# A change to a kernel

A Trainium2 kernel in raw Bass. Each change is traced through the code before it is run; then its result is given, and at the end why.

## The inputs

The reference program's inputs, by name, type and shape:

~~~text
L0_attn_x: float32 [8, 256, 128]
L0_attn_Wq: float32 [128, 128]
L0_attn_bq: float32 [128]
L0_attn_Wk: float32 [128, 128]
L0_attn_bk: float32 [128]
L0_attn_Wv: float32 [128, 128]
L0_attn_bv: float32 [128]
L0_attn_Wo: float32 [128, 128]
L0_attn_bo: float32 [128]
L0_ffn_gate_w: float32 [16, 128]
L0_ffn_w1: float32 [16, 128, 512]
L0_ffn_w2: float32 [16, 512, 128]
L1_attn_Wq: float32 [128, 128]
L1_attn_bq: float32 [128]
L1_attn_Wk: float32 [128, 128]
L1_attn_bk: float32 [128]
L1_attn_Wv: float32 [128, 128]
L1_attn_bv: float32 [128]
L1_attn_Wo: float32 [128, 128]
L1_attn_bo: float32 [128]
L1_ffn_W1: float32 [128, 512]
L1_ffn_b1: float32 [512]
L1_ffn_W2: float32 [512, 128]
L1_ffn_b2: float32 [128]
~~~

## The kernel

This version passes the check below. Parts that the changes do not touch are left out, as marked.

~~~python
from contextlib import ExitStack
import concourse.bass as bass
from concourse import mybir
F32 = mybir.dt.float32
BF16 = mybir.dt.bfloat16
U32 = mybir.dt.uint32
ALU = mybir.AluOpType
ACT = mybir.ActivationFunctionType
AX_X = mybir.AxisListType.X
P = 128
BATCH, SEQ, DM = 8, 256, 128
HEADS = 16
HD = DM // HEADS
HV = HD + 1
TILES = BATCH * SEQ // P
TOKENS = TILES * P
CH = 4
CHUNKS = TILES // CH
CT = CH * P
KT = SEQ // P
GROUPS = 4
JH = HEADS // GROUPS
ITERS = BATCH * GROUPS
VW = JH * HV
TOPU = 27
ROUNDS = 4
MASKED = 1024.0
SCALE = HD ** -0.5
EPS = 1e-5
NEG = -3.0e38
EXPERTS, HID = 16, 512
HC = HID // P
CAP = 160
CAPH = CAP // 2
SLOTS = EXPERTS * CAP
RING = 8
XB = 4
ER = TILES * EXPERTS
PARTS = 3
STACK = PARTS * PARTS * HD
def build(nc, x, w0, bqk0, bv0, bo0, gate, w1, w2, w5, bqk1, bv1, bo1, ffw1, ffb1, ffw2, ffb2,
          ident_d, neg_ident_d, hmask_d, cos_d, sin_d, triu_d, rev_d, spill_d, out):
    with ExitStack() as ctx:
        def sb(name, shape, dt=F32):
            return ctx.enter_context(nc.sbuf_tensor(name, shape, dt))
        def sem(name):
            return ctx.enter_context(nc.semaphore(name))
        def pair(name):
            return [sem(f"{name}0"), sem(f"{name}1")]
        dispatched = nc.dram_tensor("dispatched", (SLOTS + TOKENS, DM), F32, kind="Internal").ap()
        parts_d = nc.dram_tensor("parts_d", (BATCH, 2, PARTS, HD, HEADS * SEQ), BF16, kind="Internal").ap()
        expert_out = nc.dram_tensor("expert_out", (SLOTS, DM), F32, kind="Internal").ap()
        ident = sb("ident", [P, P])
        neg_half = sb("neg_half", [P, TILES])
        warm = sb("warm", [P, 1])
        hmask = sb("hmask", [P, HEADS])
        wqkvo = [sb("wqkvo0", [P, 4, DM]), sb("wqkvo1", [P, 6, DM])]
        bqk = [sb("bqk0_sb", [P, 2]), sb("bqk1_sb", [P, 4])]
        bv_b = [sb("bv0_sb", [P, DM]), sb("bv1_sb", [P, DM])]
        bo_b = [sb("bo0_sb", [P, DM]), sb("bo1_sb", [P, DM])]
        cos_t = sb("cos_t", [P, CT])
        sin_t = sb("sin_t", [P, CT])
        gate_sb = sb("gate_sb", [P, EXPERTS])
        triu = sb("triu", [P, P])
        zero_rows = sb("zero_rows", [P, DM])
        triu_b = sb("triu_b", [P, P], BF16)
        ones_b = sb("ones_b", [P, P], BF16)
        rev = sb("rev", [P, TILES, EXPERTS])
        spill = sb("spill", [P, TILES])
        ffw1_sb = sb("ffw1_sb", [P, HID])
        ffw2_sb = sb("ffw2_sb", [P, HC, DM])
        ffb1_sb = sb("ffb1_sb", [P, HC])
        ffb2_b = sb("ffb2_b", [P, DM])
        ring = sb("ring", [P, 2, RING * HID])
        w1_ring = ring[:, 0, :].rearrange("p (r h) -> p r h", r=RING)
        w2_ring = ring[:, 1, :].rearrange("p (r c d) -> p r c d", r=RING, c=HC)
        stack = ring[:].rearrange("p a n -> p (a n)").bitcast(BF16).rearrange("p (r n) -> p r n", n=SEQ)
        x_sb = sb("x_sb", [P, TILES, DM])
        xn_all = sb("xn_all", [P, TILES, DM])
        stats = sb("stats", [P, TILES, 6])
        ln_mv = sb("ln_mv", [P, TILES, 2])
        ln_ve = sb("ln_ve", [P, TILES])
        ln_rstd = sb("ln_rstd", [P, TILES])
        rowsT = sb("rowsT", [P, 2, CT])
        rope_t = sb("rope_t", [P, 2, 2, CT])
        qk_all = sb("qk_all", [P, 2, TOKENS])
        q_st = sb("q_st", [P, JH, SEQ])
        v_all = sb("v_all", [P, TILES, GROUPS, VW])
        v_st = sb("v_st", [P, KT, JH, 32])
        ot_sb = sb("ot_sb", [P, SEQ])
        top = sb("top", [P, 2, 4, 8 * ROUNDS])
        peak = sb("peak", [P, 2, 4])
        rest = sb("rest", [P, 4, SEQ])
        mask = sb("mask", [P, 2, 4, SEQ])
        k_st = sb("k_st", [P, JH, SEQ])
        neg_ident = sb("neg_ident", [P, P])
        row_max = sb("row_max", [P, 4, 2])
        negm = sb("negm", [P, 2, 4])
        s_sb = sb("s_sb", [P, 2, 4, SEQ])
        e_sb = sb("e_sb", [P, 2, 4, SEQ])
        pt_sb = sb("pt_sb", [P, 2, 2, KT, SEQ])
        recip = sb("recip", [P, KT, JH])
        hT = sb("hT", [P, 2, HC, CT])
        rope = [e_sb[:].rearrange("p a b n -> p (a b n)").rearrange("p (i j n) -> p i j n", i=2, j=2), rope_t]
        parts = [hT[:, s].rearrange("p c n -> p (c n)").bitcast(BF16).rearrange("p (a i n) -> p a i n", i=2, n=CT) for s in range(2)]
        left = s_sb[:, 0].rearrange("p u n -> p (u n)").rearrange("p (i n) -> p i n", i=2)
        logits = sb("logits", [P, TILES, EXPERTS])
        rt = sb("rt", [P, 4, TILES, EXPERTS])
        mask_b = sb("mask_b", [P, TILES, EXPERTS], BF16)
        rs = sb("rs", [P, 9, TILES])
        slot_idx = sb("slot_idx", [P, TILES], U32)
        back_idx = sb("back_idx", [P, TILES], U32)
        xg = sb("xg", [CAPH, 2, XB * 2, DM])
        y_sb = sb("y_sb", [CAPH, RING, 2, DM])
        ehT = sb("ehT", [P, 2, HC, CAP])
        xeT = sb("xeT", [P, 2, CAP])
        yT = sb("yT", [P, 2, CAP])
        ps = ctx.enter_context(nc.psum_tensor("ps", [P, 8, 512], F32))
        x_in = [sem(f"x_in{c}") for c in range(CHUNKS)]
        consts_in, late_in, route_in, ff_in = sem("consts_in"), sem("late_in"), sem("route_in"), sem("ff_in")
        setup_done = sem("setup_done")
        setup_dve = sem("setup_dve")
        stats_done = sem("stats_done")
        ln_step = sem("ln_step")
        rstd_done = sem("rstd_done")
        normed = sem("normed")
        bias_added = sem("bias_added")
        rows_T = sem("rows_T")
        rowsT_saved = sem("rowsT_saved")
        proj_done = pair("proj_done")
        q_saved, k_saved, v_saved = pair("q_saved"), pair("k_saved"), pair("v_saved")
        rope_in = sem("rope_in")
        rope_step_q, rope_step_k = sem("rope_step_q"), sem("rope_step_k")
        q_staged, v_staged = sem("q_staged"), pair("v_staged")
        scores_done = pair("scores_done")
        k_staged = sem("k_staged")
        top_step = sem("top_step")
        peak_done, tops_done, mask_go = sem("peak_done"), sem("tops_done"), sem("mask_go")
        masked = sem("masked")
        max_done = sem("max_done")
        neg_done = sem("neg_done")
        exp_done = sem("exp_done")
        scores_saved = sem("scores_saved")
        probs_T = pair("probs_T")
        pt_done = pair("pt_done")
        pt_done_v = sem("pt_done_v")
        pv_done = pair("pv_done")
        ot_saved = pair("ot_saved")
        ctx_T = pair("ctx_T")
        recip_done, ctx_done = pair("recip_done"), pair("ctx_done")
        out_done, res_done = pair("out_done"), pair("res_done")
        logits_done, logits_saved = sem("logits_done"), sem("logits_saved")
        rstep = sem("rstep")
        gate_exp = sem("gate_exp")
        mask_done = sem("mask_done")
        cum_done = sem("cum_done")
        slots_ready = sem("slots_ready")
        zeroed = sem("zeroed")
        scattered = sem("scattered")
        xg_in = [sem(f"xg_in{s}") for s in range(2)]
        w_in = [sem(f"w_in{r}") for r in range(RING)]
        w_again = [sem(f"w_again{r}") for r in range(RING)]
        xe_T, xeT_done = sem("xe_T"), sem("xeT_done")
        eh_done, relu_done = sem("eh_done"), sem("relu_done")
        ey_done, yT_saved = sem("ey_done"), sem("yT_saved")
        y_turned, y_saved = sem("y_turned"), sem("y_saved")
        y_out = sem("y_out")
        gathered = [sem(f"gathered{c}") for c in range(CHUNKS)]
        moe_added = sem("moe_added")
        h_done, h_saved_a, h_saved_v = sem("h_done"), sem("h_saved_a"), sem("h_saved_v")
        ff_done, added = sem("ff_done"), sem("added")
        part_made, left_made, parts_out, stack_zeroed, stack_in = (sem(n) for n in (
            "part_made", "left_made", "parts_out", "stack_zeroed", "stack_in"))
        stored = sem("stored")
        block = ctx.enter_context(nc.Block())
        ps_q, ps_k, ps_v, ps_qr, ps_kr = (ps[:, i, :] for i in range(2, 7))
        ps_down = ps[:, 3, :]
        def ps_T(m):
            return ps[:, m % 2, :]
        def ps_qkv0(c):
            own, other = c % 2, 1 - c % 2
            return [ps[:, i, :] for i in ((2, 3, 4) if c == 0 else (other, own, other))]
        def ps_out(L):
            return ps[:, 2 if L else 1, :]
        ps_logits = ps[:, 0, 0:CH * EXPERTS]
        ps_scores0 = ps[:, 2:4, :].rearrange("p a (b n) -> p (a b) n", b=KT)
        def ps_scores(hp):
            return ps[:, 2 * hp:2 * hp + 2, :].rearrange("p a (b n) -> p (a b) n", b=KT)
        ps_o = ps[:, 6, 0:SEQ]
        ps_ctx = ps[:, 7, 0:SEQ]
        def staggered(a, b):
            order = [(a, 0), (a, 1)] + [e for c in range(2, CHUNKS) for e in ((a, c), (b, c - 2))]
            return order + [(b, CHUNKS - 2), (b, CHUNKS - 1)]
        IN0 = [("qkv0", c) for c in range(CHUNKS)]
        OUT0 = [e for c in range(CHUNKS) for e in (("out0", c), ("gates", c))]
        IN1 = [("qkv1", c) for c in range(CHUNKS)]
        OUT1 = staggered("out1", "mlp")
        AT = {e: m for m, e in enumerate(IN0 + OUT0 + IN1 + OUT1)}
        LEAD = 3
        OUT_LAG = 3
        OUT_AT = [(c + 1) * ITERS // CHUNKS - 1 + OUT_LAG for c in range(CHUNKS - 1)]
        LOOPS = list(zip([LEAD] + [i + 2 for i in OUT_AT], OUT_AT + [ITERS - 1]))
        NORMS = {"qkv0": 0, "gates": 1, "qkv1": 2, "mlp": 3}
        def mask_unit(engine, hp, u):
            engine.tensor_scalar(mask[:, hp, u, :], s_sb[:, hp, u, :], top[:, hp, u, TOPU - 1:TOPU], peak[:, hp, u:u + 1],
                                 ALU.is_lt, ALU.add).then_inc(masked, 1)
        def rotate(engine, queue, c, j, step, done):
            r = rope[c % 2]
            queue.wait_ge(rope_in, 4 * c + 2 * j + 2)
            for i, f in enumerate((cos_t, sin_t)):
                engine.tensor_tensor(r[:, i, j, :], r[:, i, j, :], f[:], ALU.mult).then_inc(step, 1)
            queue.wait_ge(step, 2 * c + 2)
            engine.tensor_tensor(qk_all[:, j, c * CT:(c + 1) * CT], r[:, 0, j, :], r[:, 1, j, :], ALU.add).then_inc(done, 1)
        @block.sync
        def _(sp):
            rows = x.rearrange("b (t p) d -> p (b t) d", p=P)
            for c in range(CHUNKS):
                sp.dma_start(x_sb[:, c * CH:(c + 1) * CH, :], rows[:, c * CH:(c + 1) * CH, :]).then_inc(x_in[c], 16)
            for dst, src in ((ident[:], ident_d), (neg_ident[:], neg_ident_d), (hmask[:], hmask_d), (wqkvo[0][:], w0), (bqk[0][:], bqk0),
                             (bv_b[0][:], bv0.partition_broadcast(P)), (bo_b[0][:], bo0.partition_broadcast(P))):
                sp.dma_start(dst, src).then_inc(consts_in, 16)
            for dst, src in ((wqkvo[1][:], w5), (bqk[1][:], bqk1), (bv_b[1][:], bv1.partition_broadcast(P)),
                             (bo_b[1][:], bo1.partition_broadcast(P)), (cos_t[:], cos_d), (sin_t[:], sin_d)):
                sp.dma_start(dst, src).then_inc(late_in, 16)
            for dst, src in ((gate_sb[:], gate), (triu[:], triu_d), (rev[:], rev_d), (spill[:], spill_d)):
                sp.dma_start(dst, src).then_inc(route_in, 16)
            for dst, src in ((ffw1_sb[:], ffw1), (ffw2_sb[:], ffw2.rearrange("(c p) d -> p c d", p=P)),
                             (ffb1_sb[:], ffb1), (ffb2_b[:], ffb2.partition_broadcast(P))):
                sp.dma_start(dst, src).then_inc(ff_in, 16)
            for r in range(RING):
                sp.dma_start(w1_ring[:, r], w1[r]).then_inc(w_in[r], 16)
                sp.dma_start(w2_ring[:, r], w2[r].rearrange("(c p) d -> p c d", p=P)).then_inc(w_in[r], 16)
            sp.wait_ge(setup_dve, 2)
            sp.dma_start(dispatched[0:SLOTS, :].rearrange("(a p) d -> p a d", p=P), zero_rows[:].unsqueeze(1).to_broadcast([P, SLOTS // P, DM])).then_inc(zeroed, 16)
            sp.wait_ge(scattered, 16 * TILES)
            def load_rows(i, s):
                e0 = i * RING + s * XB
                sp.dma_start(xg[:, s], dispatched[bass.ds(e0 * CAP, XB * CAP), :].rearrange("(a p) d -> p a d", p=CAPH))\
                    .then_inc(xg_in[s], 16)
            def store_rows(i, r):
                e = i * RING + r
                sp.wait_ge(y_saved, i * RING + r + 1)
                sp.dma_start(expert_out[bass.ds(e * CAP, CAP), :].rearrange("(a p) d -> p a d", p=CAPH), y_sb[:, r])\
                    .then_inc(y_out, 16)
            load_rows(0, 0)
            load_rows(0, 1)
            for r in range(RING):
                store_rows(0, r)
                if r % XB == XB - 1:
                    load_rows(1, r // XB)
            for r in range(RING):
                store_rows(1, r)
            sp.wait_ge(stack_zeroed, 2 * RING)
            for c in range(CHUNKS):
                sp.wait_ge(part_made, PARTS * (c + 1))
                for b in (2 * c, 2 * c + 1):
                    for a in range(PARTS):
                        for i in range(2):
                            sp.dma_start(parts_d[b, i, a].rearrange("d (h t) -> h d t", h=HEADS),
                                         parts[c % 2][:, a, i, b % 2 * SEQ:(b % 2 + 1) * SEQ]).then_inc(parts_out, 16)
                    sp.wait_ge(parts_out, 16 * 2 * PARTS * (b + 1))
                    if b >= 2:
                        sp.wait_ge(scores_done[1], 2 * GROUPS * (b - 1))
                    if b:
                        sp.wait_ge(stack_in, 16 * 4 * b)
                    rows = b % 2 * 2 * HEADS
                    for a in range(PARTS):
                        sp.dma_start(stack[a * STACK // PARTS:(a + 1) * STACK // PARTS, rows:rows + HEADS, :],
                                     parts_d[b, 0, a].unsqueeze(0).to_broadcast([PARTS, HD, HEADS * SEQ])).then_inc(stack_in, 16)
                    sp.dma_start(stack[0:STACK, rows + HEADS:rows + 2 * HEADS, :],
                                 parts_d[b, 1].rearrange("a d n -> (a d) n").unsqueeze(0).to_broadcast([PARTS, PARTS * HD, HEADS * SEQ]))\
                        .then_inc(stack_in, 16)
            with sp.Fori(0, CHUNKS) as c:
                sp.wait_ge(added, c + 1)
                sp.dma_start(out.rearrange("b (t p) d -> p (b t) d", p=P)[:, bass.ds(c * CH, CH), :],
                             x_sb[:, bass.ds(c * CH, CH), :]).then_inc(stored, 16)
            sp.wait_ge(stored, 16 * CHUNKS)
        @block.gpsimd
        def _(pool):
            nc.gpsimd.memset(neg_half[:], -0.5).then_inc(setup_done, 1)
            nc.gpsimd.memset(v_st[:], 0.0).then_inc(setup_done, 1)
            nc.gpsimd.memset(v_all[:], 1.0).then_inc(setup_done, 1)
            def rstd(n, c):
                pool.wait_ge(ln_step, (CH + 1) * (n * CHUNKS + c + 1))
                if n == 0 and c == 0:
                    pool.wait_ge(setup_done, 1)
                cs = slice(c * CH, (c + 1) * CH)
                nc.gpsimd.tensor_tensor(ln_rstd[:, cs], ln_ve[:, cs], neg_half[:, cs], ALU.pow).then_inc(rstd_done, 1)
            def add_bias(n, c, bias):
                pool.wait_ge(normed, CH * (n * CHUNKS + c + 1))
                xs = x_sb[:, c * CH:(c + 1) * CH, :]
                nc.gpsimd.tensor_tensor(xs, xs, bias[:].unsqueeze(1).to_broadcast([P, CH, DM]), ALU.add).then_inc(bias_added, 1)
            def spread(dst, i, it, hp):
                b, g = it // GROUPS, it % GROUPS
                src = qk_all[:, i, bass.ds(b * SEQ, SEQ)].unsqueeze(1).to_broadcast([P, 2, SEQ])
                m = hmask[:, bass.ds(g * JH + 2 * hp, 2)].unsqueeze(2).to_broadcast([P, 2, SEQ])
                return nc.gpsimd.tensor_tensor(dst[:, 2 * hp:2 * hp + 2, :], src, m, ALU.mult)
            def stage_q(it, hp):
                if it is not first:
                    pool.wait_ge(scores_done[0], 2 * it + hp - 1)
                spread(q_st, 0, it, hp).then_inc(q_staged, 1)
            def leave(c, a):
                pool.wait_ge(part_made, PARTS * c + a + 1)
                whole = qk_all[:, :, c * CT:(c + 1) * CT] if a == 0 else left
                nc.gpsimd.tensor_tensor(left, whole, parts[c % 2][:, a], ALU.subtract).then_inc(left_made, 1)
            def stage_k(it, hp):
                if it is not first:
                    pool.wait_ge(probs_T[0], 2 * (2 * it + hp - 1))
                spread(k_st, 1, it, hp).then_inc(k_staged, 1)
            def masks(it, hp):
                n = 2 * it + hp
                pool.wait_ge(peak_done, n + 1)
                if it is not first:
                    pool.wait_ge(probs_T[0], 2 * (n - 1))
                pool.wait_ge(tops_done, 4 * n + 4)
                pool.sem_inc(mask_go, 1)
                for u in range(4):
                    mask_unit(nc.gpsimd, hp, u)
            def stage_v(L, it):
                b, g = it // GROUPS, it % GROUPS
                if it is not first:
                    pool.wait_ge(pv_done[L], 2 * it)
                nc.gpsimd.tensor_copy(
                    v_st[:, :, :, 0:HV],
                    v_all[:, bass.ds(b * KT, KT), bass.ds(g, 1), :].rearrange("p t a (j d) -> p t (a j) d", d=HV),
                ).then_inc(v_staged[L], 1)
            first = 0
            def serve0():
                pool.wait_ge(q_saved[0], 1)
                def half(it, hp, values, following):
                    if following is not None:
                        stage_q(following, hp)
                    stage_k(it, hp)
                    if values is not None and hp == 0:
                        stage_v(0, values)
                    masks(it, hp)
                def step(it):
                    half(it, 0, it - 1, it + 1)
                    half(it, 1, it - 1, it + 1)
                stage_q(first, 0)
                stage_q(first, 1)
                pool.wait_ge(k_saved[0], 1)
                pool.wait_ge(v_saved[0], CH)
                pool.wait_ge(setup_done, 3)
                for it in range(LEAD):
                    for hp in range(2):
                        n = 2 * it + hp
                        half(it, hp, it - 1 if it else None, it + 1)
                        if n + 2 < CHUNKS:
                            rstd(0, n + 2)
                        if n < CHUNKS:
                            add_bias(0, n, bo_b[0])
                pool.wait_ge(q_saved[0], CHUNKS)
                pool.wait_ge(k_saved[0], CHUNKS)
                pool.wait_ge(v_saved[0], TILES)
                for c, (start, end) in enumerate(LOOPS):
                    with pool.Fori(start, end) as it:
                        step(it)
                    if c < len(OUT_AT):
                        step(end)
                        step(end + 1)
                        rstd(1, c)
                half(ITERS - 1, 0, ITERS - 2, None)
                stage_k(ITERS - 1, 1)
                stage_v(0, ITERS - 1)
            def serve1():
                pool.wait_ge(q_saved[1], CHUNKS)
                pool.wait_ge(v_saved[1], TILES)
                stage_v(1, first)
                done = 2
                for c in range(1, CHUNKS):
                    for a in range(PARTS):
                        stage_v(1, done + a - 1)
                        if a:
                            leave(c, a - 1)
                    end = ITERS if c == CHUNKS - 1 else c * ITERS // CHUNKS
                    for t in range(c - 1, CHUNKS if c == CHUNKS - 1 else c):
                        add_bias(2, t, bo_b[1])
                    with pool.Fori(done + PARTS, end) as it:
                        stage_v(1, it - 1)
                    done = end
                stage_v(1, ITERS - 1)
            rstd(0, 0)
            rstd(0, 1)
            pool.wait_ge(consts_in, 16 * 7)
            serve0()
            rstd(1, CHUNKS - 1)
            pool.wait_ge(zeroed, 16)
            pool.wait_ge(slots_ready, 2)
            for t in range(TILES):
                pool.indirect_dma_start(dispatched[:, :], bass.IndirectOffsetOnAxis(slot_idx[:, t:t + 1], 0),
                                        xn_all[:, t, :], None).then_inc(scattered, 16)
            for r in range(RING):
                pool.wait_ge(ey_done, r + 1)
                pool.dma_start(w1_ring[:, r], w1[RING + r]).then_inc(w_again[r], 16)
                pool.dma_start(w2_ring[:, r], w2[RING + r].rearrange("(c p) d -> p c d", p=P)).then_inc(w_again[r], 16)
            pool.wait_ge(y_out, 16 * EXPERTS)
            pool.wait_ge(scattered, 16 * TILES)
            for c in range(CHUNKS + 1):
                if c < CHUNKS:
                    for t in range(c * CH, (c + 1) * CH):
                        pool.indirect_dma_start(xn_all[:, t, :], None, expert_out[:, :],
                                                bass.IndirectOffsetOnAxis(back_idx[:, t:t + 1], 0)).then_inc(gathered[c], 16)
                if c:
                    rstd(2, c - 1)
            pool.wait_ge(late_in, 16 * 6)
            for c in range(CHUNKS):
                rotate(nc.gpsimd, pool, c, 0, rope_step_q, q_saved[1])
                if c == 0:
                    for a in range(PARTS - 1):
                        leave(0, a)
            serve1()
            pool.wait_ge(ff_in, 16 * 4)
            for c in range(CHUNKS):
                rstd(3, c)
                if c:
                    add_bias(3, c - 1, ffb2_b)
            add_bias(3, CHUNKS - 1, ffb2_b)
        @block.scalar
        def _(act):
            def save_rowsT(use, c):
                m = AT[use, c]
                act.wait_ge(rows_T, m + 1)
                nc.scalar.activation(rowsT[:, m % 2, :], ps_T(m), ACT.Copy).then_inc(rowsT_saved, 1)
            def save_q(c):
                act.wait_ge(proj_done[0], 3 * c + 1)
                nc.scalar.activation(qk_all[:, 0, c * CT:(c + 1) * CT], ps_qkv0(c)[0], ACT.Identity, bias=bqk[0][:, 0:1]).then_inc(q_saved[0], 1)
            def save_rope(c):
                if c >= 2:
                    act.wait_ge(q_saved[1], c - 1)
                    act.wait_ge(k_saved[1], c - 1)
                for n, (i, j, p) in enumerate(((0, 0, ps_q), (1, 0, ps_qr), (0, 1, ps_k), (1, 1, ps_kr))):
                    act.wait_ge(proj_done[1], 5 * c + 1 + n)
                    nc.scalar.activation(rope[c % 2][:, i, j, :], p, ACT.Identity, bias=bqk[1][:, 2 * i + j:2 * i + j + 1]).then_inc(rope_in, 1)
            def part(c, a):
                if a == 0:
                    act.wait_ge(q_saved[1], c + 1)
                    act.wait_ge(k_saved[1], c + 1)
                    if c >= 2:
                        act.wait_ge(parts_out, 16 * 4 * PARTS * (c - 1))
                else:
                    act.wait_ge(left_made, (PARTS - 1) * c + a)
                whole = qk_all[:, :, c * CT:(c + 1) * CT] if a == 0 else left
                nc.scalar.activation(parts[c % 2][:, a], whole, ACT.Copy).then_inc(part_made, 1)
            def save_logits(c):
                act.wait_ge(logits_done, c + 1)
                nc.scalar.activation(logits[:, c * CH:(c + 1) * CH, :], ps_logits.rearrange("p (t e) -> p t e", e=EXPERTS),
                                     ACT.Copy).then_inc(logits_saved, 1)
            def save_hidden(c):
                for i in range(2):
                    act.wait_ge(h_done, HC * c + i + 1)
                    nc.scalar.activation(hT[:, c % 2, i, :], ps[:, 4 + i, :], ACT.Relu, bias=ffb1_sb[:, i:i + 1]).then_inc(h_saved_a, 1)
            def walk(entries):
                for (use, c), following in zip(entries, entries[1:] + [None]):
                    if following:
                        save_rowsT(*following)
                    if use == "mlp":
                        save_hidden(c)
            def exps(it, hp):
                n = 2 * it + hp
                act.wait_ge(neg_done, n + 1)
                if it is not first:
                    act.wait_ge(probs_T[1], 2 * (n - 1))
                src = ps_scores(hp)
                for u in range(4):
                    nc.scalar.activation(e_sb[:, hp, u, :], src[:, u, :], ACT.Exp,
                                         bias=negm[:, hp, u:u + 1], scale=SCALE).then_inc(exp_done, 1)
            def save_scores(it, hp):
                act.wait_ge(scores_done[0], 2 * it + hp + 1)
                if it is not first:
                    act.wait_ge(masked, 4 * (2 * it + hp - 1))
                nc.scalar.activation(s_sb[:, hp], ps_scores0, ACT.Copy).then_inc(scores_saved, 1)
            def top_exps(it, hp):
                n = 2 * it + hp
                for jj in range(2):
                    act.wait_ge(probs_T[0], 2 * n + jj + 1)
                    if it is not first:
                        act.wait_ge(pv_done[0], n - 1)
                    nc.scalar.activation(pt_sb[:, hp, jj].rearrange("p a n -> p (a n)"), ps[:, 4 + jj, :], ACT.Exp, scale=SCALE)\
                        .then_inc(pt_done[0], 1)
            def attention0():
                second = 1
                def first_half(it):
                    save_scores(it, 0)
                    if it is not first:
                        top_exps(it - 1, 0)
                    if it is not first and it is not second:
                        save_ot(0, it - 2)
                def second_half(it):
                    save_scores(it, 1)
                    if it is not first:
                        top_exps(it - 1, 1)
                for n in range(2 * LEAD):
                    (second_half if n % 2 else first_half)(n // 2)
                    if 1 <= n - 1 < CHUNKS:
                        save_rowsT("qkv0", n - 1)
                        save_q(n - 1)
                for c, (start, end) in enumerate(LOOPS):
                    with act.Fori(start, end) as it:
                        first_half(it)
                        second_half(it)
                    first_half(end)
                    second_half(end)
                    if c:
                        save_rowsT("gates", c - 1)
                        save_logits(c - 1)
                    if c < len(OUT_AT):
                        first_half(end + 1)
                        second_half(end + 1)
                        save_rowsT("out0", c)
                top_exps(ITERS - 1, 0)
                save_ot(0, ITERS - 2)
                top_exps(ITERS - 1, 1)
                save_ot(0, ITERS - 1)
            def save_pt(it, hp):
                n = 2 * it + hp
                act.wait_ge(probs_T[1], 2 * n + 1)
                if it is not first:
                    act.wait_ge(pv_done[1], n - 1)
                nc.scalar.activation(pt_sb[:, hp, 0].rearrange("p a n -> p (a n)"), ps[:, 4, :], ACT.Copy).then_inc(pt_done[1], 1)
            def save_ot(L, it):
                act.wait_ge(pv_done[L], 2 * it + 2)
                if it is not first:
                    act.wait_ge(ctx_T[L], it)
                nc.scalar.activation(ot_sb[:], ps_o, ACT.Copy).then_inc(ot_saved[L], 1)
            first = 0
            def attention1():
                def step(it, prev, before_prev):
                    if before_prev is not None:
                        save_ot(1, before_prev)
                    exps(it, 0)
                    if prev is not None:
                        save_pt(prev, 1)
                    exps(it, 1)
                    save_pt(it, 0)
                step(first, None, None)
                step(1, first, None)
                done = 2
                for c in range(1, CHUNKS):
                    for a in range(PARTS):
                        step(done + a, done + a - 1, done + a - 2)
                        part(c, a)
                    end = ITERS if c == CHUNKS - 1 else c * ITERS // CHUNKS
                    with act.Fori(done + PARTS, end) as it:
                        step(it, it - 1, it - 2)
                    done = end
                save_ot(1, ITERS - 2)
                save_rowsT("out1", 0)
                save_pt(ITERS - 1, 1)
                save_rowsT("out1", 1)
                save_ot(1, ITERS - 1)
            act.wait_ge(setup_done, 1)
            nc.scalar.activation(warm[:], neg_half[:, 0:1], ACT.Exp)
            act.wait_ge(consts_in, 16 * 7)
            save_rowsT("qkv0", 0)
            save_q(0)
            attention0()
            save_rowsT("out0", CHUNKS - 1)
            save_rowsT("gates", CHUNKS - 1)
            save_logits(CHUNKS - 1)
            act.wait_ge(rstep, 2)
            nc.scalar.activation(rt[:, 1], rt[:, 0], ACT.Exp).then_inc(gate_exp, 1)
            def save_yT(e):
                act.wait_ge(ey_done, e + 1)
                if e >= 2:
                    act.wait_ge(y_turned, e - 1)
                nc.scalar.activation(yT[:, e % 2, :], ps[:, 6 + e % 2, 2 * DM:2 * DM + CAP], ACT.Copy).then_inc(yT_saved, 1)
            def save_y(e):
                act.wait_ge(y_turned, e + 1)
                if e >= RING:
                    act.wait_ge(y_out, 16 * (e - RING + 1))
                nc.scalar.activation(y_sb[:, e % RING].rearrange("p a d -> p (a d)"),
                                     ps[0:CAPH, 6 + e % 2, 0:2 * DM], ACT.Copy).then_inc(y_saved, 1)
            for e in range(EXPERTS):
                act.wait_ge(xe_T, e + 1)
                if e >= 2:
                    act.wait_ge(eh_done, 2 * (e - 2) + 2)
                nc.scalar.activation(xeT[:, e % 2, :], ps[:, e % 2, 0:CAP], ACT.Copy).then_inc(xeT_done, 1)
                if e >= 2:
                    save_yT(e - 2)
                if e >= 3:
                    save_y(e - 3)
            save_yT(EXPERTS - 2)
            save_y(EXPERTS - 3)
            save_yT(EXPERTS - 1)
            save_y(EXPERTS - 2)
            save_y(EXPERTS - 1)
            act.wait_ge(late_in, 16 * 6)
            save_rowsT("qkv1", 0)
            save_rope(0)
            save_rowsT("qkv1", 1)
            save_rowsT("qkv1", 2)
            part(0, 0)
            save_rope(1)
            part(0, 1)
            save_rowsT("qkv1", 3)
            save_rope(2)
            part(0, 2)
            save_rope(3)
            act.wait_ge(q_saved[1], 3)
            act.wait_ge(k_saved[1], 3)
            attention1()
            act.wait_ge(ff_in, 16 * 4)
            walk(OUT1[1:])
        @block.tensor
        def _(pe):
            first = 0
            def turn_rows(use, c):
                m = AT[use, c]
                if use == "out1":
                    pe.wait_ge(ctx_done[1], (c + 1) * ITERS // CHUNKS)
                if use in NORMS:
                    pe.wait_ge(normed, CH * (NORMS[use] * CHUNKS + c + 1))
                if m >= 2:
                    pe.wait_ge(rowsT_saved, m - 1)
                for t in range(CH):
                    mm = nc.tensor.transpose(ps_T(m)[:, t * P:(t + 1) * P], xn_all[:, c * CH + t, :], ident[:])
                mm.then_inc(rows_T, 1)
            def qkv(L, c, rT, tile):
                w = wqkvo[L]
                if L and c:
                    pe.wait_ge(rope_in, 4 * c)
                    pe.wait_ge(v_saved[1], CH * c)
                q, k, v = (ps_q, ps_k, ps_v) if L else ps_qkv0(c)
                nc.tensor.matmul(q, w[:, 0, :], rT, start=True, stop=True).then_inc(proj_done[L], 1)
                if L == 1:
                    nc.tensor.matmul(ps_qr, w[:, 4, :], rT, start=True, stop=True).then_inc(proj_done[L], 1)
                nc.tensor.matmul(k, w[:, 1, :], rT, start=True, stop=True).then_inc(proj_done[L], 1)
                if L == 1:
                    nc.tensor.matmul(ps_kr, w[:, 5, :], rT, start=True, stop=True).then_inc(proj_done[L], 1)
                if L == 0 and c:
                    pe.wait_ge(q_saved[0], c + 1)
                for t in range(CH):
                    mm = nc.tensor.matmul(v[:, t * P:(t + 1) * P], tile(t), w[:, 2, :], start=True, stop=True)
                mm.then_inc(proj_done[L], 1)
            def project(L, c, tile):
                if L and c:
                    pe.wait_ge(res_done[1], c)
                for t in range(CH):
                    mm = nc.tensor.matmul(ps_out(L)[:, t * P:(t + 1) * P], tile(t), wqkvo[L][:, 3, :], start=True, stop=True)
                mm.then_inc(out_done[L], 1)
            def gates(c, tile):
                for t in range(CH):
                    mm = nc.tensor.matmul(ps_logits[:, t * EXPERTS:(t + 1) * EXPERTS], tile(t), gate_sb[:], start=True, stop=True)
                mm.then_inc(logits_done, 1)
            def beside(use, c):
                if use == "qkv0":
                    pe.wait_ge(k_saved[0], c)
                    pe.wait_ge(v_saved[0], CH * c)
                elif use == "out0":
                    if c:
                        pe.wait_ge(logits_saved, c)
                    pe.wait_ge(ctx_done[0], (c + 1) * ITERS // CHUNKS)
                elif use == "gates":
                    pe.wait_ge(res_done[0], c + 1)
                turn_rows(use, c)
                product(use, c)
            def mlp(c, rT):
                for i in range(HC):
                    if c:
                        pe.wait_ge(h_saved_a if i < 2 else h_saved_v, 2 * c)
                    nc.tensor.matmul(ps[:, 4 + i, :], ffw1_sb[:, i * P:(i + 1) * P], rT, start=True, stop=True).then_inc(h_done, 1)
                if c:
                    mlp_down(c - 1)
                if c == CHUNKS - 1:
                    mlp_down(c)
            def mlp_down(c):
                pe.wait_ge(h_saved_a, 2 * c + 2)
                pe.wait_ge(h_saved_v, 2 * c + 2)
                if c:
                    pe.wait_ge(added, c)
                for t in range(CH):
                    for i in range(HC):
                        mm = nc.tensor.matmul(ps_down[:, t * P:(t + 1) * P], hT[:, c % 2, i, t * P:(t + 1) * P], ffw2_sb[:, i, :],
                                              start=(i == 0), stop=(i == HC - 1))
                mm.then_inc(ff_done, 1)
            def product(use, c):
                m = AT[use, c]
                pe.wait_ge(rowsT_saved, m + 1)
                rT = rowsT[:, m % 2, :]
                def tile(t):
                    return rT[:, t * P:(t + 1) * P]
                if use in ("qkv0", "qkv1"):
                    qkv(int(use[3]), c, rT, tile)
                elif use in ("out0", "out1"):
                    project(int(use[3]), c, tile)
                elif use == "gates":
                    gates(c, tile)
                else:
                    mlp(c, rT)
            def walk(entries):
                for e, following in zip(entries, entries[1:] + [None]):
                    if following:
                        turn_rows(*following)
                    product(*e)
# ... lines 696 to 733 left out
            def turn(it, hp):
                n = 2 * it + hp
                for jj in range(2):
                    pe.wait_ge(exp_done, 4 * n + 2 * jj + 2)
                    if not (it is first and hp == 0):
                        pe.wait_ge(pt_done_v if jj else pt_done[1], n)
                    for kt in range(KT):
                        for qt in range(KT):
                            mm = nc.tensor.transpose(ps[:, 4 + jj, kt * SEQ + qt * P:kt * SEQ + (qt + 1) * P],
                                                     e_sb[:, hp, 2 * jj + qt, kt * P:(kt + 1) * P], ident[:])
                    mm.then_inc(probs_T[1], 1)
# ... lines 745 to 761 left out
            def turn_back(L, it):
                pe.wait_ge(ot_saved[L], it + 1)
                if it is not first:
                    pe.wait_ge(ctx_done[L], it)
                for qt in range(KT):
                    mm = nc.tensor.transpose(ps_ctx[:, qt * P:(qt + 1) * P], ot_sb[:, qt * P:(qt + 1) * P], ident[:])
                mm.then_inc(ctx_T[L], 1)
            def attention0():
                second = 1
                def first_half(it):
                    scores(0, it, 0)
                    masked_scores(it - 1, 0)
                    if it is not second:
                        sum_values(0, it - 2, 1)
                def second_half(it, use=None, c=None):
                    scores(0, it, 1)
                    masked_scores(it - 1, 1)
                    sum_values(0, it - 1, 0)
                    if use:
                        beside(use, c)
                    if it is not second:
                        turn_back(0, it - 2)
# ... lines 784 to 814 left out
                def first_step(it):
                    scores(1, it, 1)
                    turn(it - 1, 1)
                    if it is not second:
                        turn_back(1, it - 2)
                    sum_values(1, it - 1, 0)
                def second_step(it):
                    if it is not last:
                        scores(1, it + 1, 0)
                    if it is not first:
                        sum_values(1, it - 1, 1)
                    turn(it, 0)
# ... lines 827 to 860 left out
            def expert_rows(e):
                s = (e // XB) % 2
                pe.wait_ge(xg_in[s], 16 * (e // RING + 1))
                if e >= 2:
                    pe.wait_ge(xeT_done, e - 1)
                for a in range(2):
                    mm = nc.tensor.transpose(ps[:, e % 2, a * CAPH:(a + 1) * CAPH], xg[:, s, 2 * (e % XB) + a, :], ident[0:CAPH, 0:CAPH])
                mm.then_inc(xe_T, 1)
            def expert_up(e):
                r = e % RING
                pe.wait_ge(w_in[r] if e < RING else w_again[r], 32)
                pe.wait_ge(xeT_done, e + 1)
                if e >= 2:
                    pe.wait_ge(relu_done, 2 * (e - 2) + 2)
                for bank in range(2):
                    for i in range(2):
                        c = 2 * bank + i
                        mm = nc.tensor.matmul(ps[:, 2 + 2 * (e % 2) + bank, i * CAP:(i + 1) * CAP],
                                              w1_ring[:, r, c * P:(c + 1) * P], xeT[:, e % 2, :], start=True, stop=True)
                    mm.then_inc(eh_done, 1)
            def expert_down(e):
                pe.wait_ge(relu_done, 2 * e + 2)
                if e >= 2:
                    pe.wait_ge(y_saved, e - 1)
                for c in range(HC):
                    mm = nc.tensor.matmul(ps[:, 6 + e % 2, 2 * DM:2 * DM + CAP], w2_ring[:, e % RING, c, :], ehT[:, e % 2, c, :],
                                          start=(c == 0), stop=(c == HC - 1))
                mm.then_inc(ey_done, 1)
            def expert_back(e):
                pe.wait_ge(yT_saved, e + 1)
                for a in range(2):
                    mm = nc.tensor.transpose(ps[0:CAPH, 6 + e % 2, a * DM:(a + 1) * DM], yT[:, e % 2, a * CAPH:(a + 1) * CAPH], ident[:])
                mm.then_inc(y_turned, 1)
# ... lines 894 to 924 left out
        def _(dve):
            first = 0
            def row_stats(n, c):
                for t in range(c * CH, (c + 1) * CH):
                    last = nc.vector.bn_stats(stats[:, t, :], x_sb[:, t, :])
                last.then_inc(stats_done, 1)
                dve.wait_ge(stats_done, n * CHUNKS + c + 1)
                for t in range(c * CH, (c + 1) * CH):
                    nc.vector.bn_aggr(ln_mv[:, t, :], stats[:, t, :]).then_inc(ln_step, 1)
                dve.wait_ge(ln_step, (CH + 1) * (n * CHUNKS + c) + CH)
                cs = slice(c * CH, (c + 1) * CH)
                nc.vector.tensor_scalar(ln_ve[:, cs], ln_mv[:, cs, 1], EPS, None, ALU.add).then_inc(ln_step, 1)
            def normalize(n, c):
                dve.wait_ge(rstd_done, n * CHUNKS + c + 1)
                for t in range(c * CH, (c + 1) * CH):
                    nc.vector.tensor_scalar(xn_all[:, t, :], x_sb[:, t, :], ln_mv[:, t, 0:1], ln_rstd[:, t:t + 1],
                                            ALU.subtract, ALU.mult).then_inc(normed, 1)
            def save_v(L, c, count):
                dve.wait_ge(proj_done[L], count)
                v = ps_v if L else ps_qkv0(c)[2]
                for t in range(CH):
                    dst = v_all[:, c * CH + t].rearrange("p g (j d) -> p g j d", d=HV)[:, :, :, 0:HD]
                    nc.vector.tensor_tensor(dst, v[:, t * P:(t + 1) * P].rearrange("p (g j d) -> p g j d", g=GROUPS, j=JH),
                                            bv_b[L][:].rearrange("p (g j d) -> p g j d", g=GROUPS, j=JH), ALU.add).then_inc(v_saved[L], 1)
            def save_kv0(c):
                dve.wait_ge(proj_done[0], 3 * c + 2)
                nc.vector.tensor_scalar(qk_all[:, 1, c * CT:(c + 1) * CT], ps_qkv0(c)[1], bqk[0][:, 1:2], None, ALU.add).then_inc(k_saved[0], 1)
                save_v(0, c, 3 * c + 3)
            def save_kv1(c):
                save_v(1, c, 5 * c + 5)
                rotate(nc.vector, dve, c, 1, rope_step_k, k_saved[1])
# ... lines 956 to 982 left out
            def max_half(it, hp):
                s = ps_scores(hp)
                dve.wait_ge(scores_done[1], 2 * it + hp + 1)
                nc.vector.tensor_reduce(row_max[:, :, hp], s, AX_X, ALU.max).then_inc(max_done, 1)
                dve.wait_ge(max_done, 2 * it + hp + 1)
                nc.vector.tensor_scalar(negm[:, hp, :], row_max[:, :, hp], -SCALE, None, ALU.mult).then_inc(neg_done, 1)
            def reciprocals(L, it):
                dve.wait_ge(ctx_T[L], it + 1)
                v = ps_ctx.rearrange("p (q j d) -> p q j d", q=KT, j=JH)
                nc.vector.reciprocal(recip[:], v[:, :, :, HD]).then_inc(recip_done[L], 1)
            def contexts(L, it):
                b, g = it // GROUPS, it % GROUPS
                v = ps_ctx.rearrange("p (q j d) -> p q j d", q=KT, j=JH)
                dve.wait_ge(recip_done[L], it + 1)
                dst = xn_all[:, bass.ds(b * KT, KT), bass.ds(g * JH * HD, JH * HD)].rearrange("p q (j d) -> p q j d", d=HD)
                nc.vector.tensor_tensor(dst, v[:, :, :, 0:HD], recip[:].unsqueeze(3).to_broadcast([P, KT, JH, HD]), ALU.mult)\
                    .then_inc(ctx_done[L], 1)
# ... lines 1000 to 1009 left out
                def step(it):
                    top_half(it, 0)
                    reciprocals(0, it - OUT_LAG)
                    top_half(it, 1, it - OUT_LAG)
# ... lines 1014 to 1032 left out
            def save_pt(it, hp):
                n = 2 * it + hp
                dve.wait_ge(probs_T[1], 2 * n + 2)
                if it is not first:
                    dve.wait_ge(pv_done[1], n - 1)
                nc.vector.tensor_copy(pt_sb[:, hp, 1].rearrange("p a n -> p (a n)"), ps[:, 5, :]).then_inc(pt_done_v, 1)
# ... lines 1039 to 1058 left out
            def add_attention(L, c):
                dve.wait_ge(bias_added, (L * CHUNKS) + c + 1)
                dve.wait_ge(out_done[L], c + 1)
                xs = x_sb[:, c * CH:(c + 1) * CH, :]
                nc.vector.tensor_tensor(xs, xs, ps_out(L).rearrange("p (t d) -> p t d", d=DM), ALU.add).then_inc(res_done[L], 1)
                dve.wait_ge(res_done[L], c + 1)
                row_stats(2 * L + 1, c)
# ... lines 1066 to 1080 left out
            def step(ins):
                ins.then_inc(rstep, 1)
                steps[0] += 1
                dve.wait_ge(rstep, steps[0])
            def col(a):
                return a.unsqueeze(2).to_broadcast([P, TILES, EXPERTS])
# ... lines 1087 to 1109 left out
            def clear_slot(e):
                dve.wait_ge(ey_done, e + 1)
                for w in (w1_ring, w2_ring):
                    nc.vector.memset(w[STACK // 32 * 32:P, e % RING], 0.0).then_inc(stack_zeroed, 1)
            for e in range(EXPERTS):
                for bank in range(2):
# ... lines 1116 to 1118 left out
                    nc.vector.tensor_scalar(ehT[:, e % 2, 2 * bank:2 * bank + 2, :].rearrange("p c n -> p (c n)"),
                                            ps[:, 2 + 2 * (e % 2) + bank, 0:2 * CAP], 0.0, None, ALU.max).then_inc(relu_done, 1)
                if e >= RING + 2:
                    clear_slot(e - 2)
            clear_slot(EXPERTS - 2)
            clear_slot(EXPERTS - 1)
            def add_moe(c):
                dve.wait_ge(gathered[c], 16 * CH)
                for t in range(c * CH, (c + 1) * CH):
                    nc.vector.scalar_tensor_tensor(out=x_sb[:, t, :], in0=xn_all[:, t, :], scalar=weight[:, t:t + 1], in1=x_sb[:, t, :],
                                                   op0=ALU.mult, op1=ALU.add).then_inc(moe_added, 1)
                dve.wait_ge(moe_added, CH * (c + 1))
                row_stats(2, c)
# ... lines 1132 to 1142 left out
            def save_hidden(c):
                for i in range(2, HC):
                    dve.wait_ge(h_done, HC * c + i + 1)
                    nc.vector.tensor_scalar(hT[:, c % 2, i, :], ps[:, 4 + i, :], ffb1_sb[:, i:i + 1], 0.0, ALU.add, ALU.max).then_inc(h_saved_v, 1)
            def add_mlp(c):
                dve.wait_ge(bias_added, 2 * CHUNKS + c + 1)
                dve.wait_ge(ff_done, c + 1)
                xs = x_sb[:, c * CH:(c + 1) * CH, :]
                nc.vector.tensor_tensor(xs, xs, ps_down.rearrange("p (t d) -> p t d", d=DM), ALU.add).then_inc(added, 1)
# ... lines 1152 to 1160 left out
def kernel(**inputs):
# ... lines 1162 to 1167 left out
    def columns(*rows):
        return np.ascontiguousarray(np.stack(rows, axis=1))
    d = np.arange(DM) % HD
    inv_freq = (f32(1.0) / f32(10000.0) ** (np.arange(0, HD, 2, dtype=f32) / f32(HD))).astype(f32)
    angle = (inv_freq[d % (HD // 2)][:, None] * np.tile(np.arange(SEQ, dtype=f32), CT // SEQ)[None, :]).astype(f32)
# ... lines 1173 to 1202 left out
    args = {k: nc.dram_tensor(f"in_{k}", v.shape, F32, kind="ExternalInput").ap() for k, v in arrays.items()}
    out = nc.dram_tensor("out_0", (BATCH, SEQ, DM), F32, kind="ExternalOutput").ap()
# ... lines 1205 to 1208 left out
~~~

## The check

Each version is built for the chip and then run in the instruction-level simulator with its race detector on. The run must end, and the outputs must be finite and agree with the reference within bounds. A version can fail by a data race, a semaphore race, a deadlock, NaN or inf, wrong values, a read of memory that it has not written, or a refusal by the build. The simulator fills memory that was never written with NaN and refuses most reads of bytes that still belong to an earlier tile.

## Change 1, to the kernel above

~~~diff
--- before.py
+++ after.py
@@ -246,7 +246,8 @@
             load_rows(0, 1)
             for r in range(RING):
                 store_rows(0, r)
-                if r % XB == XB - 1:
+                if r % XB == XB - 2:
+                    sp.wait_ge(xe_T, r + 2)
                     load_rows(1, r // XB)
             for r in range(RING):
                 store_rows(1, r)
~~~

### Trace

1. The diff has one hunk, in the sync engine's expert section. The reload of `xg[:, s]` for the second group of eight experts moves from after `store_rows(0, r)` at r = 3 and 7 to after r = 2 and 6, and gains `sp.wait_ge(xe_T, r + 2)`. Touched: buffer `xg` (two halves, XB * 2 = 8 rows each), semaphores `xe_T`, `xg_in[s]`, and the order against `y_saved` waits.

2. Indices: RING = 8, XB = 4. The condition `r % XB == XB - 2` holds at r = 2 and r = 6. `r // XB` gives 0 and 1, so `load_rows(1, 0)` and `load_rows(1, 1)` are still issued once each. Their e0 values are 8 and 12, unchanged.

3. Which experts read `xg[:, 0]`? `expert_rows(e)` uses `s = (e // XB) % 2`, so e = 0..3 read half 0, e = 4..7 half 1, e = 8..11 half 0 again. Before overwriting half 0, the transposes of expert 3 must be complete. `mm.then_inc(xe_T, 1)` is on the last of two transposes of each expert, and nothing else in the printed code increments `xe_T`. After expert e, `xe_T` is e + 1. Expert 3 done means `xe_T` >= 4.

4. The new wait at r = 2 is `xe_T >= 4`; at r = 6 it is `xe_T >= 8`. These equal the expert 3 and expert 7 counts exactly, so the off-by-one question closes: the value is not one short. The increment rides on the second transpose; the Trainium skill's page on TensorE says matmuls start and complete in program order, so the first transpose of that expert, and those of earlier experts, are finished too.

5. Would the race detector accept that ordering? The increment is attached to a PE instruction and SP waits on it before issuing the DMA: a direct edge. The former order came via `y_saved` >= 4, a longer chain through the same transposes.

6. Write-after-write on `xg[:, 0]`: the first load, `load_rows(0, 0)`, must have landed. `expert_rows(0)` waits `pe.wait_ge(xg_in[s], 16 * (e // RING + 1))` = 16 before reading, and `xe_T` follows. So the first DMA is complete before the second is issued. Semaphore `xg_in[0]` goes 16 then 32; no two DMAs in flight share it, and the e = 3 wait at 16 has passed on PE before the second DMA can increment. The same holds for half 1 with e = 4..7 and `xe_T` 8. No wait can be met by mixed increments.

7. Deadlock question: does PE need something SP issues later than the wait? At r = 2, SP has issued stores for 0, 1, 2. To reach `xe_T` = 4, PE runs `expert_rows(3)`, which needs `xg_in[0]` 16 and `xeT_done` >= 2. ACT's copy for expert 1 needs only `xe_T` >= 2. At r = 6, `expert_rows(7)` needs `xg_in[1]` = 16, loaded up front, and `xeT_done` >= 6. ACT reaches e = 5 after `save_yT(3)` and `save_y(2)`; `save_y(e)` waits `y_out` only for e >= RING, so not here. `save_yT(3)` needs `ey_done` 4, with weights in `w_in` loaded earlier. `expert_down(e)` needs `y_saved` e - 1, made by ACT. Nothing depends on SP's stores 3 or 7.

8. PE's expert driver order (lines 827 to 860 or 894 to 924) is left out. ACT's order shows its shape: the xeT copy for e precedes `save_yT(e - 2)` and `save_y(e - 3)`. ACT reaches `save_y(2)` only at e = 5, after `act.wait_ge(xe_T, 6)`; so SP's `y_saved >= 3` at r = 2 already implies `xe_T` >= 6, and the new wait of 4 is met at once. At r = 6, `y_saved >= 7` comes from `save_y(6)` at e = 9, after `xe_T >= 10`.

9. That last figure raises a cycle question. `save_y(6)` sits in e = 9, which waits for `xe_T` 10: experts 8 and 9, reading half 0, reloaded at r = 2, already issued. Expert 10, 11 also half 0. Half 1's reload at r = 6 needs `y_saved` 7, reached at e = 9, before expert 12 is needed. In the old code r = 7 needed `save_y(7)` at e = 10, also fine. The new order issues earlier and relaxes this.

10. DRAM side: `dispatched` rows for e = 8..15 were settled by `sp.wait_ge(scattered, 16 * TILES)`, before any `load_rows`. Earlier reading changes nothing. `store_rows(0, 3)` and later stores keep their own `y_saved` waits and touch `expert_out` and `y_sb` only.

11. Is `xe_T` a legal wait on SP, and is it in scope? It is declared beside `xeT_done` ahead of the block. It is never cleared in printed code.

12. Weighing: the riskiest access is the reload of `xg[:, 0]` after expert 3's read, closed by `sp.wait_ge(xe_T, r + 2)` = 4 and redundantly by `y_saved`. No fault was found; the forecast is a pass.

Verdict before the run: it passes the check (chance of passing: 96 in 100).

### Result

The version failed with a semaphore race.

~~~text
SemaphoreRace: Activation (I-1972) waits for semaphore $197 y_out >= 128, which can be met by SP (I-117) (incremented it to 128) and also by SP (I-131) (incremented it to 240): on hardware the wait may pass after either.
~~~

## Trying a fix

Activation's wait for `y_out >= 128` is `save_y(15)`; it counts `store_rows(0, 0)` to `store_rows(0, 7)`. SP's 240 is `store_rows(1, 6)`, expert 14, issued after `y_saved` 15. `save_y(14)` waited only for 112, which leaves out store 7, and no order across DMA engines places a later store's increments after all of store 7's. Formerly `load_rows(1, 1)` followed store 7 on SP's queue; its `xg_in[1]` count of 32 vouched for that store before expert 12. The moved condition `r % XB == XB - 2` issues the reload before store 7. A repair must complete stores 0 to 7 before store 8 is issued. A wait ahead of SP's second store loop does this and keeps both early reloads. Waits of `save_y(8)` to `save_y(14)` need only stores 0 to 6, still covered by the reloads.

~~~diff
--- before.py
+++ after.py
@@ -250,4 +250,5 @@
                     sp.wait_ge(xe_T, r + 2)
                     load_rows(1, r // XB)
+            sp.wait_ge(y_out, 16 * RING)
             for r in range(RING):
                 store_rows(1, r)
~~~

SP has issued exactly eight stores when it waits for 128, so the count needs all of them, and every later increment of `y_out` follows that wait. Store 14 can then no longer stand in for store 7. The wait adds no cycle: all eight stores and both reloads are already issued. The remaining risk is an earlier `save_y` wait that the reload order covers less well than counted, such as `save_y(11)`, which relies on `xg_in[1]`. Chance of passing: 90 in 100.

The patched version passed the check.

The pass confirms that ordering store 7 before the later stores clears the race; the patched version was not run on a chip. It cures the fault and keeps both early reloads, but gives up any overlap of store 7 with store 8. The cause's "must complete stores 0 to 7 before store 8 is issued" is too strong: it is enough that store 7 is proved complete before Activation's wait for 128, as `xg_in[1]` at 32 proved it in the passing kernel through `xe_T` 13. Whether store 8 was issued only after that there turns on PE's order of the experts, which is left out.

## Why change 1 failed

The Trainium skill's DMA page makes a semaphore increment a strongly ordered write behind that engine's earlier writes. By its k rule both transfers, 80 partitions outermost, use all 16 engines, so the reload's full count covered the stores before it. That the checker credits this chain is likely. A chip can be harmed: DMAs in flight can fill a shared count early, and ACT would overwrite `y_sb[:, 7]` under store 7 (not run).

The trace in hindsight. Step 10 is where the trace went wrong: "Earlier reading changes nothing". Its sentence on the stores' `y_saved` waits is true, but the step checked the stores' data and never counted `y_out`, whose order against the moved load changed. Step 7's "Nothing depends on SP's stores 3 or 7" is false beyond its deadlock question: `save_y(15)` waits for store 7. The same step's "ACT reaches e = 5 after `save_yT(3)` and `save_y(2)`" is also false, though harmless: in the pass for e = 5 the xeT copy comes before both, and `save_yT(2)` and `save_y(1)` are the last to precede that pass. Step 9's "relaxes this" treated the earlier issue as harmless, though it removed store 7 from what the load's completion proves.

Step 6 asked the mixed-increment question for `xg_in` alone. Asking it of `y_out` at e = 15, with 16 * 8 = 128 against the later stores, would have exposed the loss from the printed lines. Steps 3, 4 and 8 hold: the `xg` reload is safe, and the new `xe_T` wait is already met.

To carry over. When a DMA is moved ahead of another on its queue, check which waits on a semaphore shared by several transfers relied on the moved DMA's completion to prove the other had landed, and recount each threshold against later increments.
